# A change to a kernel

A Trainium2 kernel in raw Bass. Each change is traced through the code before it is run; then its result is given, and at the end why.

## The inputs

The reference program's inputs, by name, type and shape:

~~~text
x: float32 [8, 2048, 64]
adj: int32 [2048, 2048]
L0_gnn_W_w: float32 [64, 64]
L0_gnn_W_b: float32 [64]
L0_gnn_a: float32 [128, 2048]
L1_gnn_Wh: float32 [4, 64, 64]
L1_gnn_bh: float32 [4, 64]
L1_gnn_Wo: float32 [64, 256]
L1_gnn_bo: float32 [64]
L1_gnn_gamma: float32 [64]
L1_gnn_beta: float32 [64]
~~~

## The kernel

This version passes the check below. Parts that the changes do not touch are left out, as marked.

~~~python
from contextlib import ExitStack, contextmanager
import concourse.bass as bass
from concourse import mybir
ALU = mybir.AluOpType
ACT = mybir.ActivationFunctionType
AX = mybir.AxisListType
F32 = mybir.dt.float32
F16 = mybir.dt.float16
BF16 = mybir.dt.bfloat16
I32 = mybir.dt.int32
U32 = mybir.dt.uint32
P = 128
B, N, D = 8, 2048, 64
H = 4
NT = N // P
BD = B * D
BANK = 512
MASKED_SCORE = 1e16
EPS = 1e-5
LAYER1 = B * H
INSTANCES = LAYER1 + B
OPERAND_DMAS = 7
def build(nc, x, adj, w0, b0, a, wh, bh, wo, bo, gamma, beta, out):
    ctx = ExitStack()
    with ctx:
        def sb(name, shape, dt):
            return ctx.enter_context(nc.sbuf_tensor(name, shape, dt))
        def dram(name, shape, dt):
            return nc.dram_tensor(name, shape, dt, kind="Internal").ap()
        made = {}
        def sem(name):
            if name not in made:
                made[name] = ctx.enter_context(nc.semaphore(name))
            return made[name]
        h_hi_d = dram("h_hi_d", [INSTANCES * D, N], F16)
        h_lo_d = dram("h_lo_d", [INSTANCES * D, N], F16)
        h_d = dram("h_d", [INSTANCES, P, NT * D], F32)
        cat_d = dram("cat_d", [P, B * NT, H * D], F32)
        out2_d = dram("out2_d", [B, P, NT * D], F32)
        mask = sb("mask", [P, NT * N], BF16)
        xs = sb("xs", [P, B * NT * D], F32)
        x_btc = xs[:, :].rearrange("p (b t c) -> p b t c", b=B, t=NT)
        ident = sb("ident", [P, P], F32)
        ident16 = sb("ident16", [P, P], BF16)
        node_on = sb("node_on", [P, NT], F32)
        w_nat = sb("w_nat", [P, 7 * D], F32)
        w0T2 = sb("w0T2", [P, P], F32)
        whT2 = sb("whT2", [P, H * D], F32)
# ... lines 49 to 56 left out
        q_head = operands[:, 0]
        q_tail = operands[:, 1]
        k_both = operands[:, 2]
        v_rows = sb("v_rows", [P, 2, NT * D], F32)
        scores = sb("scores", [P, 2, N], F32)
        probs = sb("probs", [P, 2, N], F32)
        probsT = sb("probsT", [P, 4, BANK], F32)
        mask_slot = sb("mask_slot", [P, 2, N], BF16)
        outs = sb("outs", [P, 2, NT * D], F32)
        neg_max0 = sb("neg_max0", [P, 2], F32)
        neg_max = sb("neg_max", [P, 2], F32)
        row_sum = sb("row_sum", [P, 2, NT], F32)
        row_inv = sb("row_inv", [P, 2], F32)
        adj_slot = scores[:, :, :].bitcast(I32)
        h_hi = probs[:, :, :].rearrange("p u n -> p (u n)").bitcast(F16)
        h_lo = operands[:, 0:2].rearrange("p a u n -> p (a u n)")
        shifted = k_both[:, 0, 0:2 * BD]
        a_in = v_rows[:, :, :].rearrange("p u n -> p (u n)")
        work = probsT[:, :, :]
        work2 = outs[:, :, :].rearrange("p u n -> p (u n)").rearrange("p (k n) -> p k n", k=4)
        h32 = mask_slot[:, :, :].rearrange("p u n -> p (u n)").bitcast(F32)
        small = sb("small", [P, 4, NT], F32)
        ps = ctx.enter_context(nc.psum_tensor("ps", [P, 8, BANK], F32))
        block = ctx.enter_context(nc.Block())
        def pair(ap):
            return ap.rearrange("p (b c) -> p b c", c=D)
        def attention(first, last, eng, step):
            def head(instance, parity, fresh):
                for t in range(4):
                    def tile(lag, t=t):
                        if t >= lag:
                            return parity, t - lag
                        return None if fresh else (1 - parity, NT + t - lag)
                    step(instance * NT + t, t % 2, instance, t, parity, tile)
            def body(instance, parity):
                with strided(eng, 4, NT, 2) as t:
                    for u in range(2):
                        step(instance * NT + t + u, u, instance, t + u, parity, lambda lag: (parity, t + u - lag))
            head(first, 0, True)
            with strided(eng, first, last - 2, 2) as i:
                for k in range(2):
                    body(i + k, k)
                    head(i + k + 1, 1 - k, False)
            body(last - 2, 0)
            head(last - 1, 1, False)
            body(last - 1, 1)
            for t in range(NT, NT + 3):
                step((last - 1) * NT + t, t % 2, last - 1, None, 1, lambda lag: (1, t - lag) if t - lag < NT else None)
        @contextmanager
        def strided(eng, first, end, by):
            with eng.Fori(first // by, end // by) as i:
                yield i * by
        def col(ap, i, w=1):
            return ap[:, i * w:(i + 1) * w] if isinstance(i, int) else ap[:, bass.ts(i, w)]
        def gate(eng, name):
            eng.sem_inc(sem(f"{name}_gate"), 1)
        def since(eng, s, n):
            if not (isinstance(n, int) and n <= 0):
                eng.wait_ge(s, n)
        def p1_h(u):
            return probs[:, u, 0:2 * H * D].rearrange("p (s n) -> p s n", s=2)
        def p1_hi(u):
            return probs[:, u, 1024:1024 + 256].bitcast(F16).rearrange("p (q n) -> p q n", q=2)
        def p1_lo(u):
            return probs[:, u, 1536:1536 + 256].bitcast(F16).rearrange("p (q n) -> p q n", q=2)
        def p1_x(u):
            return scores[:, u, 0:P]
        def p1_xT(u):
            return scores[:, u, P:2 * P]
        def p2_in(u):
            return scores[:, u, 0:2 * H * D]
        def p2_zT(u):
            return scores[:, u, 512:1024].rearrange("p (k s n) -> p k s n", k=2, s=2)
        def p2_h(u):
            return probs[:, u, 0:2 * D]
        def p2_hi(u):
            return probs[:, u, 128:192].bitcast(F16)
        def p2_lo(u):
            return probs[:, u, 256:320].bitcast(F16)
        f_y, f_c, f_q, f_o = probs[:, 0, 0:1024], probs[:, 0, 1024:2048], probs[:, 1, 0:1024], probs[:, 1, 1024:2048]
        ones16 = k_both[:, 1, 0:P]
        @block.sync
        def _(sp):
# ... lines 140 to 153 left out
            def load_adj(t, u):
                sp.dma_start(adj_slot[:, u, :],
                             adj.rearrange("(p t) m -> p (t m)", t=NT)[:, bass.ts(t, N)]).then_inc(sem(f"adj_loaded{u}"), 16)
# ... lines 157 to 168 left out
            with sp.Fori(0, B) as b:
                with strided(sp, 0, NT // 2, 2) as tp:
                    for u in range(2):
                        k = b * (NT // 2) + tp + u
                        sp.wait_ge(sem("p1_h_copied"), k + 1)
                        for h in range(H):
                            sp.dma_start(h_d[b * H + h][:, bass.ts(tp + u, 2 * D)].rearrange("p (s d) -> p s d", s=2),
                                         p1_h(u)[:, :, h * D:(h + 1) * D]).then_inc(sem(f"p1_stored{u}"), 16)
                        sp.wait_ge(sem("p1_lo"), k + 1)
                        for part, d in ((p1_hi, h_hi_d), (p1_lo, h_lo_d)):
                            for q in range(2):
                                sp.dma_start(d[bass.ds(b * (H * D) + q * P, P), bass.ts(tp + u, 2 * P)],
                                             part(u)[:, q, :]).then_inc(sem(f"p1_stored{u}"), 16)
            for u in range(2):
                sp.wait_ge(sem(f"p1_stored{u}"), 16 * 8 * (B * NT // 4))
            def load(instance, parity):
                s = sem(f"operands{parity}")
                rows_ = bass.ds(instance * D, D) if not isinstance(instance, int) else slice(instance * D, instance * D + D)
                for half in range(2):
                    w = slice(half * D, half * D + D)
                    sp.dma_start(q_head[w, parity, :], h_hi_d[rows_, :]).then_inc(s, 16)
                    sp.dma_start(q_tail[w, parity, :], h_lo_d[rows_, :]).then_inc(s, 16)
                    sp.dma_start(k_both[w, parity, :], (h_lo_d if half else h_hi_d)[rows_, :]).then_inc(s, 16)
                sp.dma_start(v_rows[:, parity, :], h_d[instance]).then_inc(s, 16)
            load(0, 0)
            load(1, 1)
            def finished(i, parity):
                sp.wait_ge(sem("normed"), (i + 1) * NT)
            def serve1(b, h, more):
                i = b * H + h
                finished(i, h % 2)
                sp.dma_start(cat_d[:, bass.ts(b, NT), h * D:(h + 1) * D],
                             outs[:, h % 2, :].rearrange("p (t d) -> p t d", t=NT)).then_inc(sem(f"out_stored{h % 2}"), 16)
                if more:
                    load(i + 2, h % 2)
            with sp.Fori(0, B - 1) as b:
                for h in range(H):
                    serve1(b, h, True)
            for h in range(H):
                serve1(B - 1, h, h < 2)
            for u in range(2):
                sp.wait_ge(sem(f"out_stored{u}"), 16 * (LAYER1 // 2))
            def load_cat(k, u):
                sp.dma_start(p2_in(u), cat_d[:, bass.ts(k, 2), :].rearrange("p t d -> p (t d)")).then_inc(sem(f"p2_in{u}"), 16)
            load_cat(0, 0)
            load_cat(1, 1)
            with strided(sp, 2, B * NT // 2, 2) as k:
                for u in range(2):
                    sp.wait_ge(sem("p2_zT"), k + u - 1)
                    load_cat(k + u, u)
            for u in range(2):
                sp.wait_ge(sem(f"p2_stored{u}"), 16 * 5 * (B * NT // 4))
            load(LAYER1, 0)
            load(LAYER1 + 1, 1)
            def serve2(b, u, more):
                finished(b + LAYER1, u)
                sp.dma_start(out2_d[b], outs[:, u, :]).then_inc(sem(f"out_stored{u}"), 16)
                if more:
                    load(b + LAYER1 + 2, u)
            with strided(sp, 0, B - 2, 2) as b:
                for u in range(2):
                    serve2(b + u, u, True)
            for u in range(2):
                serve2(B - 2 + u, u, False)
            for u in range(2):
                sp.wait_ge(sem(f"out_stored{u}"), 16 * (INSTANCES // 2))
            with sp.Fori(0, B) as b:
                sp.dma_start(f_y, out2_d[b]).then_inc(sem("f_in"), 16)
# ... lines 237 to 240 left out
        def _(pool):
            pool.memset(ident[:, :], 0.0).then_inc(sem("pool_const"), 1)
            pool.memset(node_on[:, :], 1.0).then_inc(sem("pool_const"), 1)
            pool.memset(half_neg[:, :], -0.5).then_inc(sem("pool_const"), 1)
            pool.memset(w0T2[:, :], 0.0).then_inc(sem("w0T2_cleared"), 1)
            pool.memset(shifted[0:1, :], 0.0).then_inc(sem("shift_cleared"), 1)
            pool.wait_ge(sem("pool_const"), 3)
            pool.affine_select(out=ident[:, :], in_=ident[:, :], compare_op=ALU.not_equal, fill=1.0,
                               base=0, pattern=[[-1, P]], channel_multiplier=1).then_inc(sem("pool_const"), 1)
            pool.memset(node_on[0:1, 0:1], 0.0).then_inc(sem("pool_const"), 1)
            pool.wait_ge(sem("pool_const"), 5)
            pool.tensor_copy(ident16[:, :], ident[:, :]).then_inc(sem("pool_const"), 1)
            pool.wait_ge(sem("x_loaded"), 16 * B)
            with strided(pool, 0, NT, 2) as t:
                for u in range(2):
                    pool.wait_ge(sem("xT"), t + u)
                    gate(pool, "pool")
                    pool.tensor_copy(pair(work[:, u, :]), x_btc[:, :, t + u, :]).then_inc(sem("x_staged"), 1)
            with pool.Fori(0, NT) as i:
                pool.wait_ge(sem("a_var"), i + 1)
                pool.tensor_tensor(small[:, 3, 0:B], small[:, 2, 0:B], half_neg[:, 0:B], ALU.pow).then_inc(sem("a_rstd"), 1)
            pool.wait_ge(sem("x1_done"), NT)
            with strided(pool, 0, B * NT // 2, 2) as k:
                for u in range(2):
                    pool.wait_ge(sem("p1_xT"), k + u)
                    gate(pool, "pool")
                    pool.tensor_copy(p1_x(u), col(xs, k + u, P)).then_inc(sem("p1_x"), 1)
            def step(g, u, instance, t, parity, tile):
                if t is None:
                    return
                since(pool, sem("masked1"), g - 1)
                gate(pool, "pool")
                pool.tensor_copy(mask_slot[:, u, :].bitcast(U32), col(mask, t, N).bitcast(U32)).then_inc(sem("mask_staged"), 1)
            pool.wait_ge(sem("mask_ready"), NT)
            attention(0, LAYER1, pool, step)
            with pool.Fori(0, B) as b:
                with strided(pool, 0, NT // 2, 2) as tp:
                    for u in range(2):
                        k = b * (NT // 2) + tp + u
                        pool.wait_ge(sem("p2_h_copied"), k + 1)
                        pool.dma_start(h_d[b + LAYER1][:, bass.ts(tp + u, 2 * D)], p2_h(u)).then_inc(sem(f"p2_stored{u}"), 16)
                        pool.wait_ge(sem("p2_lo"), k + 1)
                        for part, d in ((p2_hi, h_hi_d), (p2_lo, h_lo_d)):
                            for s in range(2):
                                pool.dma_start(d[bass.ds((b + LAYER1) * D, D), bass.ds((tp + u) * (2 * P) + s * P, P)],
                                               part(u)[s * D:(s + 1) * D, :]).then_inc(sem(f"p2_stored{u}"), 16)
            attention(LAYER1, INSTANCES, pool, step)
            with pool.Fori(0, 2 * B) as i:
                pool.wait_ge(sem("f_var"), i + 1)
                pool.tensor_tensor(small[:, 3, :], small[:, 2, :], half_neg[:, :], ALU.pow).then_inc(sem("f_rstd"), 1)
        @block.tensor
        def _(pe):
            pe.wait_ge(sem("pool_const"), 6)
            pe.wait_ge(sem("weights_loaded"), 16 * 10)
            pe.transpose(ps[0:D, 0, 0:D], w_nat[0:D, 0:D], ident[0:D, 0:D])
            for k in range(2):
# ... lines 297 to 327 left out
            with strided(pe, 0, NT // 4, 2) as sweep:
                for u in range(2):
                    pe.wait_ge(sem("neigh_free"), 4 * (sweep + u) + 4)
                    pe.wait_ge(sem("mask_made"), 1)
                    def products(t, hi, lo, start, stop):
                        for j in range(4):
                            m = mask[:, bass.ds(t * N + (sweep + u) * (4 * P) + j * P, P)]
                            pe.matmul(ps[:, 4 * u + j, :], m, hi, start=start, stop=False)
                            last = pe.matmul(ps[:, 4 * u + j, :], m, lo, start=False, stop=stop)
                        return last
# ... lines 338 to 342 left out
                    products(NT - 1, h_hi[:, (NT - 2) * BD:(NT - 1) * BD], h_lo[:, (NT - 2) * BD:(NT - 1) * BD],
                             False, True).then_inc(sem("neigh_ready"), 1)
            pe.wait_ge(sem("x1_done"), NT)
            with strided(pe, 0, B * NT // 2, 2) as k:
                for u in range(2):
                    pe.wait_ge(sem("p1_x"), k + u + 1)
                    pe.wait_ge(sem("p1_xT_copied"), k + u)
                    pe.transpose(ps[:, u, 0:P], p1_x(u), ident[:, :]).then_inc(sem("p1_xT"), 1)
                    pe.wait_ge(sem("p1_xT_copied"), k + u + 1)
                    pe.wait_ge(sem("p1_h_copied"), k + u)
                    for s in range(2):
                        last = pe.matmul(ps[:, 2 + 2 * u + s, 0:H * D], p1_xT(u)[s * D:(s + 1) * D, :],
                                         whT2[s * D:(s + 1) * D, :], start=True, stop=True)
                    last.then_inc(sem("p1_h"), 1)
                    pe.wait_ge(sem("p1_h_copied"), k + u + 1)
                    pe.wait_ge(sem("p1_lo"), k + u)
                    for q in range(2):
                        for s in range(2):
                            last = pe.transpose(ps[:, 6 + u, (2 * q + s) * P:(2 * q + s + 1) * P],
                                                p1_h(u)[:, s, q * P:(q + 1) * P], ident[:, :])
                    last.then_inc(sem("p1_hT"), 1)
            def step(g, u, instance, t, parity, tile):
                def half(c):
                    since(pe, sem(f"masked{c}"), g)
                    for q in range(2):
                        o = ps[:, 2 * c + q, :]
                        w = slice((2 * c + q) * BANK, (2 * c + q + 1) * BANK)
                        k = col(k_both[:, parity], t, P)
                        pe.matmul(o, k, q_head[:, parity, w], start=True, stop=False)
                        last = pe.matmul(o, k, q_tail[:, parity, w], start=False, stop=True)
                    last.then_inc(sem(f"scores{c}"), 1)
                lagged = tile(2)
                def turn(q):
                    bank = 4 + q % 3
                    since(pe, sem(f"turned_copied{(3, 1, 2, 0)[q]}"), g - 1 if q == 3 else g - 2)
                    for j in range(4):
                        c = 4 * q + j
                        last = pe.transpose(ps[:, bank, j * P:(j + 1) * P], probs[:, u, c * P:(c + 1) * P], ident[:, :])
                    last.then_inc(sem(f"turned{q}"), 1)
                def weigh(q, old):
                    pe.wait_ge(sem(f"turned_copied{q}"), g - 1)
                    for j in range(4):
                        c = 4 * q + j
                        last = pe.matmul(ps[:, 7, 0:D], probsT[:, q, j * P:(j + 1) * P],
                                         v_rows[:, old, c * D:(c + 1) * D], start=(c == 0), stop=(c == NT - 1))
                    return last
                if t is not None:
                    if isinstance(t, int) and t == 0:
                        pe.wait_ge(sem(f"operands{parity}"), (instance - parity) * (8 * OPERAND_DMAS) + 16 * OPERAND_DMAS)
                    half(0)
                if lagged:
                    pe.wait_ge(sem("exp_done"), g - 1)
                    turn(0)
                    turn(1)
                    turn(2)
                if t is not None:
                    half(1)
                if lagged:
                    since(pe, sem("normed"), g - 2)
                    weigh(0, lagged[0])
                    turn(3)
                    weigh(1, lagged[0])
                    weigh(2, lagged[0])
                    weigh(3, lagged[0]).then_inc(sem("weighed"), 1)
            attention(0, LAYER1, pe, step)
            with strided(pe, 0, B * NT // 2, 2) as k:
                for u in range(2):
# ... lines 410 to 414 left out
                                                p2_in(u)[:, s * H * D + kk * P:s * H * D + (kk + 1) * P], ident[:, :])
                    last.then_inc(sem("p2_zT"), 1)
                    pe.wait_ge(sem("p2_zT_copied"), k + u + 1)
                    pe.wait_ge(sem("p2_h_copied"), k + u)
                    for s in range(2):
                        for kk in range(2):
                            last = pe.matmul(ps[:, 2 + u, s * D:(s + 1) * D], p2_zT(u)[:, kk, s, :], woT[:, kk, :],
                                             start=(kk == 0), stop=(kk == 1))
                    last.then_inc(sem("p2_h"), 1)
                    pe.wait_ge(sem("p2_h_copied"), k + u + 1)
                    pe.wait_ge(sem("p2_lo"), k + u)
                    pe.transpose(ps[:, 4 + u, 0:P], p2_h(u), ident[:, :]).then_inc(sem("p2_hT"), 1)
            attention(LAYER1, INSTANCES, pe, step)
        @block.scalar
        def _(act):
            act.wait_ge(sem("a_turned"), 4)
            for q in range(4):
                act.copy(aT[:, 4 * q:4 * q + 4, :], ps[:, 2 + q, :].rearrange("p (j n) -> p j n", j=4)).then_inc(sem("a_copied"), 1)
            with strided(act, 0, NT, 2) as t:
                for u in range(2):
                    act.wait_ge(sem("xT"), t + u + 1)
                    act.wait_ge(sem("h_ready"), t + u)
                    act.copy(work2[:, u, :], ps[:, 4 + u, :]).then_inc(sem("xT_copied"), 1)
                    act.wait_ge(sem("h32"), t + u + 1)
                    act.activation(h_hi[:, bass.ts(t + u, BD)], h32[:, u * BD:(u + 1) * BD], ACT.Copy,
                                   scale=node_on[:, bass.ds(t + u, 1)]).then_inc(sem("hi_made"), 1)
            act.wait_ge(sem("hsum_ready"), 1)
            act.copy(hsum[:, :], ps[:, 4, :]).then_inc(sem("hsum_copied"), 1)
            with act.Fori(0, NT) as i:
                act.wait_ge(sem("a_centred"), i + 1)
                act.square(work[:, 3, :], work[:, 2, :]).then_inc(sem("a_squared"), 1)
            with strided(act, 0, B * NT // 2, 2) as k:
                for u in range(2):
                    act.wait_ge(sem("p1_xT"), k + u + 1)
                    act.copy(p1_xT(u), ps[:, u, 0:P]).then_inc(sem("p1_xT_copied"), 1)
                    act.wait_ge(sem("p1_h"), k + u + 1)
                    act.wait_ge(sem(f"p1_stored{u}"), k * 64)
                    act.copy(p1_h(u), ps[:, 2 + 2 * u:4 + 2 * u, 0:H * D]).then_inc(sem("p1_h_copied"), 1)
                    act.wait_ge(sem("p1_hT"), k + u + 1)
                    act.copy(p1_hi(u), ps[:, 6 + u, :].rearrange("p (q n) -> p q n", q=2)).then_inc(sem("p1_hi"), 1)
            def step(g, u, instance, t, parity, tile):
                if tile(1):
                    old, tt = tile(1)
                    act.wait_ge(sem("masked1"), g)
                    since(act, sem("turned3"), g - 2)
                    act.activation(probs[:, 1 - u, :], scores[:, 1 - u, :], ACT.Exp, bias=neg_max[:, 1 - u:2 - u], scale=-1.0,
                                   accum_out=col(row_sum[:, old], tt)).then_inc(sem("exp_done"), 1)
                if tile(2):
                    for q in (0, 2):
                        act.wait_ge(sem(f"turned{q}"), g - 1)
                        since(act, sem("weighed"), g - 2)
                        act.copy(probsT[:, q, :], ps[:, 4 + q % 3, :]).then_inc(sem(f"turned_copied{q}"), 1)
            attention(0, LAYER1, act, step)
            with strided(act, 0, B * NT // 2, 2) as k:
                for u in range(2):
                    act.wait_ge(sem("p2_zT"), k + u + 1)
                    for kk in range(2):
                        last = act.activation(p2_zT(u)[:, kk], ps[:, u, kk * 2 * P:(kk + 1) * 2 * P].rearrange("p (s n) -> p s n", s=2),
                                              ACT.Identity, bias=bh_col[:, kk:kk + 1])
                    last.then_inc(sem("p2_biased"), 1)
                    act.wait_ge(sem("p2_h"), k + u + 1)
                    act.wait_ge(sem(f"p2_stored{u}"), k * 40)
                    act.copy(p2_h(u), ps[:, 2 + u, 0:2 * D]).then_inc(sem("p2_h_copied"), 1)
                    act.wait_ge(sem("p2_hT"), k + u + 1)
                    act.copy(p2_hi(u), ps[:, 4 + u, 0:P]).then_inc(sem("p2_hi"), 1)
            attention(LAYER1, INSTANCES, act, step)
            with act.Fori(0, B) as b:
                for k in range(2):
                    act.wait_ge(sem("f_centred"), 2 * b + k + 1)
                    act.square(f_q, f_c).then_inc(sem("f_squared"), 1)
        @block.vector
        def _(dve):
# ... lines 487 to 548 left out
            with dve.Fori(0, NT) as t:
# ... lines 550 to 552 left out
                m = mask[:, bass.ts(t, N)]
                dve.tensor_scalar(m, m, -1.0, MASKED_SCORE, ALU.add, ALU.mult).then_inc(sem("mask_ready"), 1)
            with strided(dve, 0, B * NT // 2, 2) as k:
                for u in range(2):
                    dve.wait_ge(sem("p1_hi"), k + u + 1)
                    dve.tensor_tensor(p1_lo(u), ps[:, 6 + u, :].rearrange("p (q n) -> p q n", q=2), p1_hi(u), ALU.subtract).then_inc(sem("p1_lo"), 1)
            def step(g, u, instance, t, parity, tile):
                def masked(c):
                    dve.wait_ge(sem(f"scores{c}"), g + 1)
                    if c == 1:
                        dve.wait_ge(sem("masked0"), g + 1)
                    w = slice(c * 2 * BANK, (c + 1) * 2 * BANK)
                    if c == 0:
                        dve.wait_ge(sem("mask_staged"), g + 1)
                        since(dve, sem("exp_done"), g - 1)
                    gate(dve, "dve")
                    start = 3.0e38 if c == 0 else neg_max0[:, u:u + 1]
                    dve.tensor_tensor_reduce(scores[:, u, w], ps[:, 2 * c:2 * c + 2, :].rearrange("p a n -> p (a n)"), mask_slot[:, u, w],
                                             -1.0, start, ALU.add, ALU.min,
                                             (neg_max0 if c == 0 else neg_max)[:, u:u + 1]).then_inc(sem(f"masked{c}"), 1)
                def copy(q):
                    dve.wait_ge(sem(f"turned{q}"), g - 1)
                    since(dve, sem("weighed"), g - 2)
                    dve.tensor_copy(probsT[:, q, :], ps[:, 4 + q % 3, :]).then_inc(sem(f"turned_copied{q}"), 1)
                if t is not None:
                    masked(0)
                if tile(3):
                    old, tt = tile(3)
                    dve.wait_ge(sem("inverse"), g - 2)
                    dve.wait_ge(sem("weighed"), g - 2)
                    if isinstance(tt, int) and tt == 0:
                        since(dve, sem(f"out_stored{parity}"), (instance - parity) * 8)
                    dve.tensor_scalar(col(outs[:, old], tt, D), ps[:, 7, 0:D], row_inv[:, 1 - u:2 - u], None, ALU.mult).then_inc(sem("normed"), 1)
                if tile(2):
                    copy(1)
                if t is not None:
                    masked(1)
                if tile(2):
                    old, tt = tile(2)
                    dve.reciprocal(row_inv[:, u:u + 1], col(row_sum[:, old], tt)).then_inc(sem("inverse"), 1)
                    copy(3)
            attention(0, LAYER1, dve, step)
            with strided(dve, 0, B * NT // 2, 2) as k:
                for u in range(2):
                    dve.wait_ge(sem("p2_biased"), k + u + 1)
                    z = scores[:, u, 512:1024]
                    dve.scalar_tensor_tensor(z, z, 0.2, z, ALU.mult, ALU.max).then_inc(sem("p2_zT_copied"), 1)
                    dve.wait_ge(sem("p2_hi"), k + u + 1)
                    dve.tensor_tensor(p2_lo(u), ps[:, 4 + u, 0:P], p2_hi(u), ALU.subtract).then_inc(sem("p2_lo"), 1)
            attention(LAYER1, INSTANCES, dve, step)
            def grid(ap):
                return ap.rearrange("p (t c) -> p t c", c=D)
            def spread(ap):
                return ap.rearrange("p (t o) -> p t o", o=1).to_broadcast([P, NT, D])
            def row(k):
                return rows[:, k:k + 1, :].to_broadcast([P, NT, D])
# ... lines 609 to 636 left out
_INS = ['x', 'adj', 'L0_gnn_W_w', 'L0_gnn_W_b', 'L0_gnn_a', 'L1_gnn_Wh', 'L1_gnn_bh', 'L1_gnn_Wo', 'L1_gnn_bo',
        'L1_gnn_gamma', 'L1_gnn_beta']
def kernel(**inputs):
# ... lines 640 to 645 left out
    for name in _INS:
        v = _np.ascontiguousarray(inputs[name])
        arrays[f"in_{name}"] = v
        args.append(nc.dram_tensor(f"in_{name}", v.shape, _mybir.dt.from_np(v.dtype), kind="ExternalInput").ap())
    args.append(nc.dram_tensor("out_0", (B, N, D), F32, kind="ExternalOutput").ap())
# ... lines 651 to 654 left out
~~~

## The check

Each version is built for the chip and then run in the instruction-level simulator with its race detector on. The run must end, and the outputs must be finite and agree with the reference within bounds. A version can fail by a data race, a semaphore race, a deadlock, NaN or inf, wrong values, a read of memory that it has not written, or a refusal by the build. The simulator fills memory that was never written with NaN and refuses most reads of bytes that still belong to an earlier tile. The race detector takes semaphore waits and drains, with what follows from them, as order. Queue order serves between TensorE's matmuls and transposes, except in the row-tile case below; on another engine it does not order a compute instruction's write after an earlier compute instruction's read, whatever the distance. It also counts as data races, when nothing orders them, two engines on one PSUM bank and 32-partition quadrant, reads included; two matmuls from different row tiles of one tiling mode into one bank and quadrant; and two Pool instructions in which different Q7 cores both read or both write the same 16 partitions, the cores being counted from each operand's start partition. A wait on an engine's compute instruction covers its earlier compute instructions. Most reads of SBUF or PSUM bytes last written under another tensor's name are refused, padding included.

## Change 1, to the kernel above

~~~diff
--- before.py
+++ after.py
@@ -15,11 +15,12 @@
 NT = N // P
 BD = B * D
 BANK = 512
+SCALE = 32768.0
 MASKED_SCORE = 1e16
 EPS = 1e-5
 LAYER1 = B * H
 INSTANCES = LAYER1 + B
-OPERAND_DMAS = 7
+OPERAND_DMAS = 8
 def build(nc, x, adj, w0, b0, a, wh, bh, wo, bo, gamma, beta, out):
     ctx = ExitStack()
     with ctx:
@@ -32,9 +33,14 @@
             if name not in made:
                 made[name] = ctx.enter_context(nc.semaphore(name))
             return made[name]
-        h_hi_d = dram("h_hi_d", [INSTANCES * D, N], F16)
-        h_lo_d = dram("h_lo_d", [INSTANCES * D, N], F16)
-        h_d = dram("h_d", [INSTANCES, P, NT * D], F32)
+        hT_hi_d = dram("hT_hi_d", [LAYER1 * D, N], F16)
+        hT_lo_d = dram("hT_lo_d", [LAYER1 * D, N], F16)
+        h_hi_d = dram("h_hi_d", [P, B * NT, H * D], F16)
+        h_lo_d = dram("h_lo_d", [P, B * NT, H * D], F16)
+        h2T_hi_d = dram("h2T_hi_d", [B * D, N], F16)
+        h2T_lo_d = dram("h2T_lo_d", [B * D, N], F16)
+        h2_hi_d = dram("h2_hi_d", [P, B * NT * D], F16)
+        h2_lo_d = dram("h2_lo_d", [P, B * NT * D], F16)
         cat_d = dram("cat_d", [P, B * NT, H * D], F32)
         out2_d = dram("out2_d", [B, P, NT * D], F32)
         mask = sb("mask", [P, NT * N], BF16)
@@ -42,6 +48,7 @@
         x_btc = xs[:, :].rearrange("p (b t c) -> p b t c", b=B, t=NT)
         ident = sb("ident", [P, P], F32)
         ident16 = sb("ident16", [P, P], BF16)
+        ident_h = sb("ident_h", [P, P], F16)
         node_on = sb("node_on", [P, NT], F32)
         w_nat = sb("w_nat", [P, 7 * D], F32)
         w0T2 = sb("w0T2", [P, P], F32)
@@ -57,10 +64,12 @@
         q_head = operands[:, 0]
         q_tail = operands[:, 1]
         k_both = operands[:, 2]
-        v_rows = sb("v_rows", [P, 2, NT * D], F32)
+        v_parts = sb("v_parts", [P, 2, 2, NT * D], F16)
+        v_hi, v_lo = v_parts[:, 0], v_parts[:, 1]
         scores = sb("scores", [P, 2, N], F32)
         probs = sb("probs", [P, 2, N], F32)
-        probsT = sb("probsT", [P, 4, BANK], F32)
+        probsT = sb("probsT", [P, 2, 4, BANK], F16)
+        probsT_hi, probsT_lo = probsT[:, 0], probsT[:, 1]
         mask_slot = sb("mask_slot", [P, 2, N], BF16)
         outs = sb("outs", [P, 2, NT * D], F32)
         neg_max0 = sb("neg_max0", [P, 2], F32)
@@ -71,8 +80,8 @@
         h_hi = probs[:, :, :].rearrange("p u n -> p (u n)").bitcast(F16)
         h_lo = operands[:, 0:2].rearrange("p a u n -> p (a u n)")
         shifted = k_both[:, 0, 0:2 * BD]
-        a_in = v_rows[:, :, :].rearrange("p u n -> p (u n)")
-        work = probsT[:, :, :]
+        a_in = v_parts[:, :, :, :].rearrange("p a u n -> p (a u n)").bitcast(F32)
+        work = probsT[:, :, :, :].rearrange("p a k n -> p (a k n)").bitcast(F32).rearrange("p (k n) -> p k n", k=4)
         work2 = outs[:, :, :].rearrange("p u n -> p (u n)").rearrange("p (k n) -> p k n", k=4)
         h32 = mask_slot[:, :, :].rearrange("p u n -> p (u n)").bitcast(F32)
         small = sb("small", [P, 4, NT], F32)
@@ -113,12 +122,16 @@
         def since(eng, s, n):
             if not (isinstance(n, int) and n <= 0):
                 eng.wait_ge(s, n)
-        def p1_h(u):
-            return probs[:, u, 0:2 * H * D].rearrange("p (s n) -> p s n", s=2)
+        def part16(u, at, n):
+            return probs[:, u, at // 2:(at + n) // 2].bitcast(F16)
         def p1_hi(u):
-            return probs[:, u, 1024:1024 + 256].bitcast(F16).rearrange("p (q n) -> p q n", q=2)
+            return part16(u, 0, 512)
         def p1_lo(u):
-            return probs[:, u, 1536:1536 + 256].bitcast(F16).rearrange("p (q n) -> p q n", q=2)
+            return part16(u, 512, 512)
+        def p1_hiT(u):
+            return part16(u, 1024, 512)
+        def p1_loT(u):
+            return part16(u, 1536, 512)
         def p1_x(u):
             return scores[:, u, 0:P]
         def p1_xT(u):
@@ -127,12 +140,16 @@
             return scores[:, u, 0:2 * H * D]
         def p2_zT(u):
             return scores[:, u, 512:1024].rearrange("p (k s n) -> p k s n", k=2, s=2)
-        def p2_h(u):
-            return probs[:, u, 0:2 * D]
         def p2_hi(u):
-            return probs[:, u, 128:192].bitcast(F16)
+            return part16(u, 0, P)
         def p2_lo(u):
-            return probs[:, u, 256:320].bitcast(F16)
+            return part16(u, P, P)
+        def p2_hiT(u):
+            return part16(u, 2 * P, P)
+        def p2_loT(u):
+            return part16(u, 3 * P, P)
+        def ps16(bank, at, n):
+            return ps[:, bank, at // 2:(at + n) // 2].bitcast(F16)
         f_y, f_c, f_q, f_o = probs[:, 0, 0:1024], probs[:, 0, 1024:2048], probs[:, 1, 0:1024], probs[:, 1, 1024:2048]
         ones16 = k_both[:, 1, 0:P]
         @block.sync
@@ -170,37 +187,47 @@
                 with strided(sp, 0, NT // 2, 2) as tp:
                     for u in range(2):
                         k = b * (NT // 2) + tp + u
-                        sp.wait_ge(sem("p1_h_copied"), k + 1)
-                        for h in range(H):
-                            sp.dma_start(h_d[b * H + h][:, bass.ts(tp + u, 2 * D)].rearrange("p (s d) -> p s d", s=2),
-                                         p1_h(u)[:, :, h * D:(h + 1) * D]).then_inc(sem(f"p1_stored{u}"), 16)
                         sp.wait_ge(sem("p1_lo"), k + 1)
                         for part, d in ((p1_hi, h_hi_d), (p1_lo, h_lo_d)):
-                            for q in range(2):
-                                sp.dma_start(d[bass.ds(b * (H * D) + q * P, P), bass.ts(tp + u, 2 * P)],
-                                             part(u)[:, q, :]).then_inc(sem(f"p1_stored{u}"), 16)
+                            sp.dma_start(d[:, bass.ts(k, 2), :],
+                                         part(u).rearrange("p (s n) -> p s n", s=2)).then_inc(sem(f"p1_stored{u}"), 16)
+                        sp.wait_ge(sem("p1_hiT"), k + 1)
+                        sp.wait_ge(sem("p1_loT"), k + 1)
+                        for part, d in ((p1_hiT, hT_hi_d), (p1_loT, hT_lo_d)):
+                            sp.dma_start(d[bass.ts(b, H * D), bass.ts(tp + u, 2 * P)].rearrange("(q p) n -> p q n", q=2),
+                                         part(u).rearrange("p (q n) -> p q n", q=2)).then_inc(sem(f"p1_stored{u}"), 16)
             for u in range(2):
-                sp.wait_ge(sem(f"p1_stored{u}"), 16 * 8 * (B * NT // 4))
-            def load(instance, parity):
+                sp.wait_ge(sem(f"p1_stored{u}"), 16 * 4 * (B * NT // 4))
+            def load(instance, parity, hT_hi, hT_lo, h_hi_rows, h_lo_rows):
                 s = sem(f"operands{parity}")
-                rows_ = bass.ds(instance * D, D) if not isinstance(instance, int) else slice(instance * D, instance * D + D)
+                rows_ = slice(instance * D, instance * D + D) if isinstance(instance, int) else bass.ts(instance, D)
                 for half in range(2):
                     w = slice(half * D, half * D + D)
-                    sp.dma_start(q_head[w, parity, :], h_hi_d[rows_, :]).then_inc(s, 16)
-                    sp.dma_start(q_tail[w, parity, :], h_lo_d[rows_, :]).then_inc(s, 16)
-                    sp.dma_start(k_both[w, parity, :], (h_lo_d if half else h_hi_d)[rows_, :]).then_inc(s, 16)
-                sp.dma_start(v_rows[:, parity, :], h_d[instance]).then_inc(s, 16)
-            load(0, 0)
-            load(1, 1)
+                    sp.dma_start(q_head[w, parity, :], hT_hi[rows_, :]).then_inc(s, 16)
+                    sp.dma_start(q_tail[w, parity, :], hT_lo[rows_, :]).then_inc(s, 16)
+                    sp.dma_start(k_both[w, parity, :], (hT_lo if half else hT_hi)[rows_, :]).then_inc(s, 16)
+                for v, d in ((v_hi, h_hi_rows), (v_lo, h_lo_rows)):
+                    sp.dma_start(v[:, parity, :].rearrange("p (t d) -> p t d", t=NT), d).then_inc(s, 16)
+            def load1(b, h):
+                load(b * H + h, h % 2, hT_hi_d, hT_lo_d,
+                     h_hi_d[:, tiles(b), h * D:(h + 1) * D], h_lo_d[:, tiles(b), h * D:(h + 1) * D])
+            def load2(b, parity):
+                load(b, parity, h2T_hi_d, h2T_lo_d,
+                     *(col(d, b, NT * D).rearrange("p (t d) -> p t d", t=NT) for d in (h2_hi_d, h2_lo_d)))
+            def tiles(b):
+                return slice(b * NT, (b + 1) * NT) if isinstance(b, int) else bass.ts(b, NT)
+            load1(0, 0)
+            load1(0, 1)
             def finished(i, parity):
                 sp.wait_ge(sem("normed"), (i + 1) * NT)
+                gate(sp, "sp")
             def serve1(b, h, more):
                 i = b * H + h
                 finished(i, h % 2)
                 sp.dma_start(cat_d[:, bass.ts(b, NT), h * D:(h + 1) * D],
                              outs[:, h % 2, :].rearrange("p (t d) -> p t d", t=NT)).then_inc(sem(f"out_stored{h % 2}"), 16)
                 if more:
-                    load(i + 2, h % 2)
+                    load1(b + h // 2, (h + 2) % H)
             with sp.Fori(0, B - 1) as b:
                 for h in range(H):
                     serve1(b, h, True)
@@ -217,14 +244,14 @@
                     sp.wait_ge(sem("p2_zT"), k + u - 1)
                     load_cat(k + u, u)
             for u in range(2):
-                sp.wait_ge(sem(f"p2_stored{u}"), 16 * 5 * (B * NT // 4))
-            load(LAYER1, 0)
-            load(LAYER1 + 1, 1)
+                sp.wait_ge(sem(f"p2_stored{u}"), 16 * 6 * (B * NT // 4))
+            load2(0, 0)
+            load2(1, 1)
             def serve2(b, u, more):
                 finished(b + LAYER1, u)
                 sp.dma_start(out2_d[b], outs[:, u, :]).then_inc(sem(f"out_stored{u}"), 16)
                 if more:
-                    load(b + LAYER1 + 2, u)
+                    load2(b + 2, u)
             with strided(sp, 0, B - 2, 2) as b:
                 for u in range(2):
                     serve2(b + u, u, True)
@@ -250,6 +277,7 @@
             pool.memset(node_on[0:1, 0:1], 0.0).then_inc(sem("pool_const"), 1)
             pool.wait_ge(sem("pool_const"), 5)
             pool.tensor_copy(ident16[:, :], ident[:, :]).then_inc(sem("pool_const"), 1)
+            pool.tensor_copy(ident_h[:, :], ident[:, :]).then_inc(sem("pool_const"), 1)
             pool.wait_ge(sem("x_loaded"), 16 * B)
             with strided(pool, 0, NT, 2) as t:
                 for u in range(2):
@@ -270,19 +298,21 @@
                     return
                 since(pool, sem("masked1"), g - 1)
                 gate(pool, "pool")
-                pool.tensor_copy(mask_slot[:, u, :].bitcast(U32), col(mask, t, N).bitcast(U32)).then_inc(sem("mask_staged"), 1)
+                pool.dma_start(mask_slot[:, u, :], col(mask, t, N)).then_inc(sem(f"mask_staged{u}"), 16)
             pool.wait_ge(sem("mask_ready"), NT)
             attention(0, LAYER1, pool, step)
             with pool.Fori(0, B) as b:
                 with strided(pool, 0, NT // 2, 2) as tp:
                     for u in range(2):
                         k = b * (NT // 2) + tp + u
-                        pool.wait_ge(sem("p2_h_copied"), k + 1)
-                        pool.dma_start(h_d[b + LAYER1][:, bass.ts(tp + u, 2 * D)], p2_h(u)).then_inc(sem(f"p2_stored{u}"), 16)
                         pool.wait_ge(sem("p2_lo"), k + 1)
-                        for part, d in ((p2_hi, h_hi_d), (p2_lo, h_lo_d)):
+                        for part, d in ((p2_hi, h2_hi_d), (p2_lo, h2_lo_d)):
+                            pool.dma_start(d[:, bass.ts(k, 2 * D)], part(u)).then_inc(sem(f"p2_stored{u}"), 16)
+                        pool.wait_ge(sem("p2_hiT"), k + 1)
+                        pool.wait_ge(sem("p2_loT"), k + 1)
+                        for part, d in ((p2_hiT, h2T_hi_d), (p2_loT, h2T_lo_d)):
                             for s in range(2):
-                                pool.dma_start(d[bass.ds((b + LAYER1) * D, D), bass.ds((tp + u) * (2 * P) + s * P, P)],
+                                pool.dma_start(d[bass.ts(b, D), bass.ds((tp + u) * (2 * P) + s * P, P)],
                                                part(u)[s * D:(s + 1) * D, :]).then_inc(sem(f"p2_stored{u}"), 16)
             attention(LAYER1, INSTANCES, pool, step)
             with pool.Fori(0, 2 * B) as i:
@@ -290,7 +320,7 @@
                 pool.tensor_tensor(small[:, 3, :], small[:, 2, :], half_neg[:, :], ALU.pow).then_inc(sem("f_rstd"), 1)
         @block.tensor
         def _(pe):
-            pe.wait_ge(sem("pool_const"), 6)
+            pe.wait_ge(sem("pool_const"), 7)
             pe.wait_ge(sem("weights_loaded"), 16 * 10)
             pe.transpose(ps[0:D, 0, 0:D], w_nat[0:D, 0:D], ident[0:D, 0:D])
             for k in range(2):
@@ -349,17 +379,16 @@
                     pe.wait_ge(sem("p1_xT_copied"), k + u)
                     pe.transpose(ps[:, u, 0:P], p1_x(u), ident[:, :]).then_inc(sem("p1_xT"), 1)
                     pe.wait_ge(sem("p1_xT_copied"), k + u + 1)
-                    pe.wait_ge(sem("p1_h_copied"), k + u)
                     for s in range(2):
                         last = pe.matmul(ps[:, 2 + 2 * u + s, 0:H * D], p1_xT(u)[s * D:(s + 1) * D, :],
                                          whT2[s * D:(s + 1) * D, :], start=True, stop=True)
                     last.then_inc(sem("p1_h"), 1)
-                    pe.wait_ge(sem("p1_h_copied"), k + u + 1)
-                    pe.wait_ge(sem("p1_lo"), k + u)
-                    for q in range(2):
-                        for s in range(2):
-                            last = pe.transpose(ps[:, 6 + u, (2 * q + s) * P:(2 * q + s + 1) * P],
-                                                p1_h(u)[:, s, q * P:(q + 1) * P], ident[:, :])
+                    pe.wait_ge(sem("p1_lo"), k + u + 1)
+                    for part, half in ((p1_hi, 0), (p1_lo, 1)):
+                        for q in range(2):
+                            for s in range(2):
+                                last = pe.transpose(ps16(6 + u, half * 512 + (2 * q + s) * P, P),
+                                                    part(u)[:, s * H * D + q * P:s * H * D + (q + 1) * P], ident_h[:, :])
                     last.then_inc(sem("p1_hT"), 1)
             def step(g, u, instance, t, parity, tile):
                 def half(c):
@@ -374,17 +403,19 @@
                 lagged = tile(2)
                 def turn(q):
                     bank = 4 + q % 3
-                    since(pe, sem(f"turned_copied{(3, 1, 2, 0)[q]}"), g - 1 if q == 3 else g - 2)
+                    since(pe, sem(f"part_lo{(3, 1, 2, 0)[q]}"), g - 1 if q == 3 else g - 2)
                     for j in range(4):
                         c = 4 * q + j
                         last = pe.transpose(ps[:, bank, j * P:(j + 1) * P], probs[:, u, c * P:(c + 1) * P], ident[:, :])
                     last.then_inc(sem(f"turned{q}"), 1)
                 def weigh(q, old):
-                    pe.wait_ge(sem(f"turned_copied{q}"), g - 1)
+                    pe.wait_ge(sem(f"part_lo{q}"), g - 1)
                     for j in range(4):
                         c = 4 * q + j
-                        last = pe.matmul(ps[:, 7, 0:D], probsT[:, q, j * P:(j + 1) * P],
-                                         v_rows[:, old, c * D:(c + 1) * D], start=(c == 0), stop=(c == NT - 1))
+                        w, v = slice(j * P, (j + 1) * P), slice(c * D, (c + 1) * D)
+                        pe.matmul(ps[:, 7, 0:D], probsT_hi[:, q, w], v_hi[:, old, v], start=(c == 0), stop=False)
+                        pe.matmul(ps[:, 7, 0:D], probsT_hi[:, q, w], v_lo[:, old, v], start=False, stop=False)
+                        last = pe.matmul(ps[:, 7, 0:D], probsT_lo[:, q, w], v_hi[:, old, v], start=False, stop=(c == NT - 1))
                     return last
                 if t is not None:
                     if isinstance(t, int) and t == 0:
@@ -415,15 +446,14 @@
                                                 p2_in(u)[:, s * H * D + kk * P:s * H * D + (kk + 1) * P], ident[:, :])
                     last.then_inc(sem("p2_zT"), 1)
                     pe.wait_ge(sem("p2_zT_copied"), k + u + 1)
-                    pe.wait_ge(sem("p2_h_copied"), k + u)
                     for s in range(2):
                         for kk in range(2):
                             last = pe.matmul(ps[:, 2 + u, s * D:(s + 1) * D], p2_zT(u)[:, kk, s, :], woT[:, kk, :],
                                              start=(kk == 0), stop=(kk == 1))
                     last.then_inc(sem("p2_h"), 1)
-                    pe.wait_ge(sem("p2_h_copied"), k + u + 1)
-                    pe.wait_ge(sem("p2_lo"), k + u)
-                    pe.transpose(ps[:, 4 + u, 0:P], p2_h(u), ident[:, :]).then_inc(sem("p2_hT"), 1)
+                    pe.wait_ge(sem("p2_lo"), k + u + 1)
+                    pe.transpose(ps16(4 + u, 0, P), p2_hi(u), ident_h[:, :])
+                    pe.transpose(ps16(4 + u, P, P), p2_lo(u), ident_h[:, :]).then_inc(sem("p2_hT"), 1)
             attention(LAYER1, INSTANCES, pe, step)
         @block.scalar
         def _(act):
@@ -448,10 +478,10 @@
                     act.wait_ge(sem("p1_xT"), k + u + 1)
                     act.copy(p1_xT(u), ps[:, u, 0:P]).then_inc(sem("p1_xT_copied"), 1)
                     act.wait_ge(sem("p1_h"), k + u + 1)
-                    act.wait_ge(sem(f"p1_stored{u}"), k * 64)
-                    act.copy(p1_h(u), ps[:, 2 + 2 * u:4 + 2 * u, 0:H * D]).then_inc(sem("p1_h_copied"), 1)
+                    act.wait_ge(sem(f"p1_stored{u}"), k * 32)
+                    act.copy(p1_hi(u).rearrange("p (s n) -> p s n", s=2), ps[:, 2 + 2 * u:4 + 2 * u, 0:H * D]).then_inc(sem("p1_hi"), 1)
                     act.wait_ge(sem("p1_hT"), k + u + 1)
-                    act.copy(p1_hi(u), ps[:, 6 + u, :].rearrange("p (q n) -> p q n", q=2)).then_inc(sem("p1_hi"), 1)
+                    act.copy(p1_hiT(u), ps16(6 + u, 0, 512)).then_inc(sem("p1_hiT"), 1)
             def step(g, u, instance, t, parity, tile):
                 if tile(1):
                     old, tt = tile(1)
@@ -460,10 +490,10 @@
                     act.activation(probs[:, 1 - u, :], scores[:, 1 - u, :], ACT.Exp, bias=neg_max[:, 1 - u:2 - u], scale=-1.0,
                                    accum_out=col(row_sum[:, old], tt)).then_inc(sem("exp_done"), 1)
                 if tile(2):
-                    for q in (0, 2):
+                    for q in range(4):
                         act.wait_ge(sem(f"turned{q}"), g - 1)
                         since(act, sem("weighed"), g - 2)
-                        act.copy(probsT[:, q, :], ps[:, 4 + q % 3, :]).then_inc(sem(f"turned_copied{q}"), 1)
+                        act.activation(probsT_hi[:, q, :], ps[:, 4 + q % 3, :], ACT.Copy, scale=SCALE).then_inc(sem(f"part_hi{q}"), 1)
             attention(0, LAYER1, act, step)
             with strided(act, 0, B * NT // 2, 2) as k:
                 for u in range(2):
@@ -473,10 +503,10 @@
                                               ACT.Identity, bias=bh_col[:, kk:kk + 1])
                     last.then_inc(sem("p2_biased"), 1)
                     act.wait_ge(sem("p2_h"), k + u + 1)
-                    act.wait_ge(sem(f"p2_stored{u}"), k * 40)
-                    act.copy(p2_h(u), ps[:, 2 + u, 0:2 * D]).then_inc(sem("p2_h_copied"), 1)
+                    act.wait_ge(sem(f"p2_stored{u}"), k * 48)
+                    act.copy(p2_hi(u), ps[:, 2 + u, 0:2 * D]).then_inc(sem("p2_hi"), 1)
                     act.wait_ge(sem("p2_hT"), k + u + 1)
-                    act.copy(p2_hi(u), ps[:, 4 + u, 0:P]).then_inc(sem("p2_hi"), 1)
+                    act.copy(p2_hiT(u), ps16(4 + u, 0, P)).then_inc(sem("p2_hiT"), 1)
             attention(LAYER1, INSTANCES, act, step)
             with act.Fori(0, B) as b:
                 for k in range(2):
@@ -555,7 +585,10 @@
             with strided(dve, 0, B * NT // 2, 2) as k:
                 for u in range(2):
                     dve.wait_ge(sem("p1_hi"), k + u + 1)
-                    dve.tensor_tensor(p1_lo(u), ps[:, 6 + u, :].rearrange("p (q n) -> p q n", q=2), p1_hi(u), ALU.subtract).then_inc(sem("p1_lo"), 1)
+                    dve.tensor_tensor(p1_lo(u).rearrange("p (s n) -> p s n", s=2), ps[:, 2 + 2 * u:4 + 2 * u, 0:H * D],
+                                      p1_hi(u).rearrange("p (s n) -> p s n", s=2), ALU.subtract).then_inc(sem("p1_lo"), 1)
+                    dve.wait_ge(sem("p1_hT"), k + u + 1)
+                    dve.tensor_copy(p1_loT(u), ps16(6 + u, 512, 512)).then_inc(sem("p1_loT"), 1)
             def step(g, u, instance, t, parity, tile):
                 def masked(c):
                     dve.wait_ge(sem(f"scores{c}"), g + 1)
@@ -563,17 +596,18 @@
                         dve.wait_ge(sem("masked0"), g + 1)
                     w = slice(c * 2 * BANK, (c + 1) * 2 * BANK)
                     if c == 0:
-                        dve.wait_ge(sem("mask_staged"), g + 1)
+                        dve.wait_ge(sem(f"mask_staged{u}"), (g - u) * 8 + 16)
                         since(dve, sem("exp_done"), g - 1)
                     gate(dve, "dve")
                     start = 3.0e38 if c == 0 else neg_max0[:, u:u + 1]
                     dve.tensor_tensor_reduce(scores[:, u, w], ps[:, 2 * c:2 * c + 2, :].rearrange("p a n -> p (a n)"), mask_slot[:, u, w],
                                              -1.0, start, ALU.add, ALU.min,
                                              (neg_max0 if c == 0 else neg_max)[:, u:u + 1]).then_inc(sem(f"masked{c}"), 1)
-                def copy(q):
-                    dve.wait_ge(sem(f"turned{q}"), g - 1)
+                def remainder(q):
+                    dve.wait_ge(sem(f"part_hi{q}"), g - 1)
                     since(dve, sem("weighed"), g - 2)
-                    dve.tensor_copy(probsT[:, q, :], ps[:, 4 + q % 3, :]).then_inc(sem(f"turned_copied{q}"), 1)
+                    dve.scalar_tensor_tensor(probsT_lo[:, q, :], ps[:, 4 + q % 3, :], SCALE, probsT_hi[:, q, :],
+                                             ALU.mult, ALU.subtract).then_inc(sem(f"part_lo{q}"), 1)
                 if t is not None:
                     masked(0)
                 if tile(3):
@@ -582,15 +616,17 @@
                     dve.wait_ge(sem("weighed"), g - 2)
                     if isinstance(tt, int) and tt == 0:
                         since(dve, sem(f"out_stored{parity}"), (instance - parity) * 8)
-                    dve.tensor_scalar(col(outs[:, old], tt, D), ps[:, 7, 0:D], row_inv[:, 1 - u:2 - u], None, ALU.mult).then_inc(sem("normed"), 1)
+                    dve.tensor_scalar(col(outs[:, old], tt, D), ps[:, 7, 0:D], row_inv[:, 1 - u:2 - u], 1.0 / SCALE, ALU.mult, ALU.mult).then_inc(sem("normed"), 1)
                 if tile(2):
-                    copy(1)
+                    remainder(0)
+                    remainder(1)
                 if t is not None:
                     masked(1)
                 if tile(2):
                     old, tt = tile(2)
                     dve.reciprocal(row_inv[:, u:u + 1], col(row_sum[:, old], tt)).then_inc(sem("inverse"), 1)
-                    copy(3)
+                    remainder(2)
+                    remainder(3)
             attention(0, LAYER1, dve, step)
             with strided(dve, 0, B * NT // 2, 2) as k:
                 for u in range(2):
@@ -598,7 +634,9 @@
                     z = scores[:, u, 512:1024]
                     dve.scalar_tensor_tensor(z, z, 0.2, z, ALU.mult, ALU.max).then_inc(sem("p2_zT_copied"), 1)
                     dve.wait_ge(sem("p2_hi"), k + u + 1)
-                    dve.tensor_tensor(p2_lo(u), ps[:, 4 + u, 0:P], p2_hi(u), ALU.subtract).then_inc(sem("p2_lo"), 1)
+                    dve.tensor_tensor(p2_lo(u), ps[:, 2 + u, 0:2 * D], p2_hi(u), ALU.subtract).then_inc(sem("p2_lo"), 1)
+                    dve.wait_ge(sem("p2_hT"), k + u + 1)
+                    dve.tensor_copy(p2_loT(u), ps16(4 + u, P, P)).then_inc(sem("p2_loT"), 1)
             attention(LAYER1, INSTANCES, dve, step)
             def grid(ap):
                 return ap.rearrange("p (t c) -> p t c", c=D)
~~~

### Trace

1. The diff in order:
- `SCALE` is added and `OPERAND_DMAS` becomes 8. The DRAM scratch is renamed and split into fp16 hi/lo, plain and transposed.
- `ident_h` is new. `v_rows` becomes `v_parts` (F16). `probsT` gets hi/lo halves. The `a_in` and `work` views are rebuilt.
- The helpers `part16`, `p1_hiT`, `p1_loT`, `p2_hiT`, `p2_loT` and `ps16` are new.
- SP: stores wait on `p1_lo`, `p1_hiT`, `p1_loT`; `p1_stored` totals 16\*4 per trip; `load1`/`load2` and `sp_gate` are new; `p2_stored` totals 16\*6.
- Pool: one more `pool_const`, mask staging by DMA on `mask_staged{u}`, and new p2 stores.
- PE: fp16 transposes into banks 6+u and 4+u; `turn` and `weigh` wait on `part_lo`; three matmuls per block.
- ACT: `p1_hi` from banks 2+2u and 3+2u, `p1_hiT` from bank 6+u, `part_hi` for all four q, and the p2 twins.
- DVE: `p1_lo`, `p1_loT`, `remainder`, rescaled `normed`, `p2_lo`, `p2_loT`.

2. Sizes and views. `v_parts` is 2\*2\*1024\*2 = 8192 bytes, as `v_rows` was (2\*1024\*4). `probsT` is 2\*4\*512\*2 = 8192, also unchanged. The F32 view of `probsT` is again [P,4,512]. Growth is `ident_h`, 256 bytes per partition. `part16(u, 1536, 512)` takes fp32 columns 768:1024, so the four p1 parts are disjoint.

3. Is `ident_h` written before PE reads it? Pool counts: three memsets, `affine_select`, the `node_on` memset, `ident16`, `ident_h`, which makes 7. `pe.wait_ge(sem("pool_const"), 7)` covers it.

4. Legality of the fp16 transposes. Input, identity and the `ps16` output are all F16, and the Trainium skill's PSUM page says a transpose writes the input dtype uncast. Its 2-byte slots pair into 4-byte words. Starts such as `half * 512 + (2 * q + s) * P` are even and runs are 128, so every element lands at its own address. ACT and DVE only read these narrow bytes from PSUM, which is allowed.

5. Mask staging. Step g uses slot u = g%2, and the completed count needed is 16\*((g-u)/2+1) = (g-u)\*8+16, which matches the wait. g=0 gives 16; g=3, u=1 gives 32; g=639 gives 5120. The slot is rewritten after `masked1` >= g-1, which covers the read at g-2. That DVE read had itself waited for the earlier DMA, so two DMAs never share the count in flight.

6. Operands. Each load issues 6+2 = 8 DMAs. Instance 2, parity 0 waits for 2\*64+128 = 256 = two loads of 128. In `serve1`, h=2 gives `load1(b + 1, 0)`, instance 4b+4 = i+2; h=1 gives `load1(b, 3)`. Both are right. `finished` keeps the overwrite behind `normed`.

7. Attention chain at g=2. ACT waits `turned{q}` >= 1, then increments `part_hi{q}` to 1. DVE waits for that, reads the same bank and increments `part_lo{q}`. Could ACT and DVE meet in one bank? For q=0 and q=3, both on bank 4, `turn(3)` waits `part_lo0` >= g-1, so ACT's q=3 read follows DVE's q=0 read. Banks 5 and 6 are ordered by `part_hi`. No collision here.

8. Deadlock over the same step: `half(1)` needs `masked1` >= g from the earlier step. `turn(0..2)` need only `part_lo` >= g-2. `remainder(0)` and `remainder(1)` need the first turns. `masked(1)` needs `half(1)`, which precedes `weigh(0)` on PE. `turn(3)` then feeds `remainder(3)`. The order closes without a cycle. `normed` divides by `SCALE`, and exponentials of at most 1 give at most 32768 in fp16.

9. p1 reuse of the matmul banks. At k+u=2, PE overwrites banks 2 and 3, last read at index 0 by ACT (`p1_hi`) and DVE (`p1_lo`). PE passed `p1_lo` >= 2 at index 1, which covers both. Stores: each slot gets 4\*16 = 64 per trip, and ACT waits k\*32, so k=2 asks 64 and k=4 asks 128. That agrees.

10. p1 reuse of bank 6+u. At index 2, PE writes bank 6 after `p1_lo` >= 3. DVE issues `p1_loT` of index 0 before that `p1_lo`, and ACT's `p1_hiT` of index 0 precedes its `p1_hi` of index 2, which DVE awaited. Reads before the next write are therefore covered.

11. Question: are the two readers of bank 6+u ordered with each other? At k=0, u=0, PE ends with `last.then_inc(sem("p1_hT"), 1)`. ACT has `act.wait_ge(sem("p1_hT"), k + u + 1)`, then `act.copy(p1_hiT(u), ps16(6 + u, 0, 512))`: bank 6, fp32 columns 0:256. DVE has `dve.wait_ge(sem("p1_hT"), k + u + 1)`, then `dve.tensor_copy(p1_loT(u), ps16(6 + u, 512, 512))`: bank 6, columns 256:512. Both cover all 128 partitions and are released by the same increment.

12. Could another wait order them? DVE's earlier wait is `p1_hi` >= 1, which ACT raises before its `p1_hiT` copy. `p1_hiT` and `p1_loT` are awaited only by SP at this point. ACT's next wait touching DVE is indirect and comes after its own copy. No path exists in either direction. Disjoint columns do not help: the Trainium skill's PSUM page says ScalarE and VectorE reads in one bank and quadrant collide even at disjoint columns. In the base code, DVE read bank 6+u only after `p1_hi`, so this order was removed. Middle and last trips repeat it, in banks 6 and 7.

13. p2 has the same shape: `act.copy(p2_hiT(u), ps16(4 + u, 0, P))` and `dve.tensor_copy(p2_loT(u), ps16(4 + u, P, P))` both wait only for `p2_hT`, in bank 4+u. That is a second instance, met later.

14. Weighing. The certain fault is the unordered ACT/DVE pair on bank 6 at the first p1 trip, before any attention step. Values, counts and liveness otherwise close; lines left out (partly left out: kernel) do not enter this pair. The forecast is a data race, as a PSUM bank conflict.

Verdict before the run: it fails with a data race (chance of passing: 4 in 100).

### Result

The version failed with a data race.

~~~text
PsumBankConflict: PSUM bank conflict (core 0): Activation READ(ps) and the earlier DVE READ(ps) both use PSUM bank 6, partitions 0-31, and nothing orders them: the earlier instruction is DVE instruction #313 and engine Activation is only synchronized with DVE instructions through #312.
Prior Instruction I-7702 : DVE TensorCopy wait:S[p1_hT]>=R[DVE_tmp_7697] out=[dt.float16@probs_set+1536:[[8192, 128], [1, 512]]] in=[dt.float16@ps_set+6656:[[8192, 128], [1, 512]]]  update:S[p1_loT]++1
Current Instruction I-6041 : ACT TensorCopy wait:S[p1_hT]>=R[Activation_tmp_6031] out=[dt.float16@probs_set+1024:[[8192, 128], [1, 512]]] in=[dt.float16@ps_set+6144:[[8192, 128], [1, 512]]]  update:S[p1_hiT]++1
~~~

## Trying a fix

Step 11 found this: I-7702 (DVE instruction #313, `p1_loT`) and I-6041 (ACT, `p1_hiT`) share bank 6, partitions 0-31; ACT is synchronized only through #312. The cure chains DVE behind `p1_hiT`, and `p2_hiT` for step 13's twin, as `remainder` follows `part_hi`.

~~~diff
--- before.py
+++ after.py
@@ -588,5 +588,5 @@
                     dve.tensor_tensor(p1_lo(u).rearrange("p (s n) -> p s n", s=2), ps[:, 2 + 2 * u:4 + 2 * u, 0:H * D],
                                       p1_hi(u).rearrange("p (s n) -> p s n", s=2), ALU.subtract).then_inc(sem("p1_lo"), 1)
-                    dve.wait_ge(sem("p1_hT"), k + u + 1)
+                    dve.wait_ge(sem("p1_hiT"), k + u + 1)
                     dve.tensor_copy(p1_loT(u), ps16(6 + u, 512, 512)).then_inc(sem("p1_loT"), 1)
             def step(g, u, instance, t, parity, tile):
@@ -636,5 +636,5 @@
                     dve.wait_ge(sem("p2_hi"), k + u + 1)
                     dve.tensor_tensor(p2_lo(u), ps[:, 2 + u, 0:2 * D], p2_hi(u), ALU.subtract).then_inc(sem("p2_lo"), 1)
-                    dve.wait_ge(sem("p2_hT"), k + u + 1)
+                    dve.wait_ge(sem("p2_hiT"), k + u + 1)
                     dve.tensor_copy(p2_loT(u), ps16(4 + u, P, P)).then_inc(sem("p2_loT"), 1)
             attention(LAYER1, INSTANCES, dve, step)
~~~

ACT raises `p1_hiT` and `p2_hiT` only after its own bank read, itself after the PE transposes, so DVE inherits both orders. ACT needs nothing from DVE between the transposes and that copy, so no cycle arises. Each count rises once per index and matches `k + u + 1`. The next PE write stays behind a later `p1_lo` or `p2_lo`. What remains is a fault in p2 or attention, which the run never reached, or in left-out lines. Chance of passing: 85 in 100.

The patched version passed the check.

The run confirms, for the simulator, that the data race is gone and that `p2`, attention and liveness hold; no run was made on a chip. The patch cures the fault: ACT's read completes before DVE's starts. It gives up only the overlap of those two reads, which one bank and quadrant does not allow. By the code, the mirrored order, ACT waiting on `p1_loT` and `p2_loT`, would also serve; it was not run. No run tested the `p2_hiT` hunk alone.

The sentence above that keeps the next PE write behind a later `p1_lo` or `p2_lo` does not hold for index 63, the last one. There the next PE writes, to bank 7 after p1 and to bank 5 after p2, come in the attention passes, behind PE's waits for `part_lo0` and `exp_done`.

## Why change 1 failed

The deciding rule is in the check and in the Trainium skill's PSUM page: ScalarE and VectorE collide on one bank and quadrant, reads included, at disjoint columns too. Before the change DVE's read waited for `p1_hi` and `p2_hi`, which ACT's read of that same bank then raised.

On a chip the copies would be harmed when the reads overlap in time: that page reports `PSUM_COLLISION`, status 1004 and mostly wrong data in the colliding readers.

The trace in hindsight. The forecast before the first run was right. Step 11 decided it, and step 12 excluded another ordering path.

Step 8 is false in "`turn(0..2)` need only `part_lo` >= g-2": PE also runs `pe.wait_ge(sem("exp_done"), g - 1)` before them, which is 1 at g=2. ACT issues that Exp in step g-1, ahead of its step-g copies, so the no-cycle conclusion stands.

Step 13's second pair, on `p2_hT`, was real by the code, but the failing run stopped before it. The pass of the patched version also bears out, for the simulator, the `mask_staged{u}` counts, operand loads, fp16 transposes, `SCALE` and liveness.

To carry over. When a change packs two results into one PSUM bank and 32-partition quadrant and hands them to ScalarE and VectorE off one TensorE semaphore, check that one engine's read is ordered after the other's completion, directly or through other waits, even when both only read and their columns are disjoint.
